# A change to a kernel

A Trainium2 kernel in Tile. Each change is traced through the code before it is run; then its result is given, and at the end why.

## The inputs

From the reference program:

~~~python
kernel_name = 'mk_macaron_d1_jaxref_r8_b676f5'
~~~

The reference program's inputs, by name, type and shape:

~~~text
L0_attn_x: float32 [8, 1024, 128]
L0_attn_W_q: float32 [512, 128]
L0_attn_W_k: float32 [512, 128]
L0_attn_W_v: float32 [128, 128]
L0_attn_W_alpha_w: float32 [512, 128]
L0_attn_W_alpha_b: float32 [512]
L0_attn_W_o: float32 [128, 128]
L0_ffn_q_node_w: float32 [15, 128]
L0_ffn_q_node_b: float32 [15]
L0_ffn_q_w1: float32 [16, 128, 64]
L0_ffn_q_b1: float32 [16, 64]
L0_ffn_q_w2: float32 [16, 64, 128]
L0_ffn_q_b2: float32 [16, 128]
L0_ffn_k_node_w: float32 [15, 128]
L0_ffn_k_node_b: float32 [15]
L0_ffn_k_w1: float32 [16, 128, 64]
L0_ffn_k_b1: float32 [16, 64]
L0_ffn_k_w2: float32 [16, 64, 128]
L0_ffn_k_b2: float32 [16, 128]
L0_ffn_v_node_w: float32 [15, 128]
L0_ffn_v_node_b: float32 [15]
L0_ffn_v_w1: float32 [16, 128, 64]
L0_ffn_v_b1: float32 [16, 64]
L0_ffn_v_w2: float32 [16, 64, 128]
L0_ffn_v_b2: float32 [16, 128]
~~~

## The kernel

This version passes the check below.

~~~python
import math
from contextlib import ExitStack
import concourse.bass as bass
import concourse.tile as tile
from concourse import mybir
from concourse.bass import ds
from concourse._compat import with_exitstack
F32 = mybir.dt.float32
F32R = mybir.dt.float32r
F16 = mybir.dt.float16
BF16 = mybir.dt.bfloat16
I32 = mybir.dt.int32
AF = mybir.ActivationFunctionType
ALU = mybir.AluOpType
AX = mybir.AxisListType
PSUM = bass.MemoryType.PSUM
DRAM = bass.MemoryType.DRAM
SYNC = mybir.DependencyInfo(mybir.DependencyClass.Sync, mybir.DependencyReason.DATA)
NOSYNC = mybir.DependencyInfo(mybir.DependencyClass.NoSync, mybir.DependencyReason.DATA)
PE = mybir.EngineType.PE
SP = mybir.EngineType.SP
P = 128
D = 128
S = 1024
TB = S // P
GB = 2
GT = GB * TB
NP = 3
NL = 16
HW = 64
NLP = NP * NL
NT = GT + NL - 1
NH = 8
DH = 64
EPS_LN = 1e-5
ONE_EPS = 1.0 + 1e-8
NEG = -3.0e38
MAGIC = 12582912.0
XS = 1024.0
WHY = "leaf numbers are clamped to 0..15 when they are computed"
C_ID, C_REQ, C_RM, C_LI, C_J, C_PB, C_TRI, C_PATH = 0, 128, 176, 224, 240, 241, 242, 370
NCON, NCONST = 242, 418
TRACE = []
TCARGS = dict(schedule_with_timeline_sim=True)
GBUF = 3
HB = 2
@with_exitstack
def macaron(ctx: ExitStack, tc: tile.TileContext, a: dict, NB: int = 8):
    nc = tc.nc
    x_in, out = a["x"], a["out"]
    NG = NB // GB
    NTOK = NB * TB
    def pool(name, bufs, **kw):
        return ctx.enter_context(tc.tile_pool(name=name, bufs=bufs, **kw))
    cp = pool("const", 1)
    drp = pool("dram", 1, space=DRAM)
    nc.scalar.preload_act_table_set("natural_log_exp_and_others")
    x_sb = cp.tile([P, NTOK, D], F32, name="x_sb")
    xv = x_in.rearrange("b (t p) d -> p (b t) d", p=P)
    con = cp.tile([P, NCON], F32, name="con")
    nc.sync.dma_start(con, a["con"][:, :NCON])
    for b in range(NB):
        nc.scalar.dma_start(x_sb[:, b * TB : (b + 1) * TB, :], xv[:, b * TB : (b + 1) * TB, :])
    ident = con[:, C_ID : C_ID + P]
    tri = cp.tile([P, P], BF16, name="tri")
    path = cp.tile([NLP, NLP], BF16, name="path")
    with tc.tile_pool(name="prep0", bufs=1) as pp:
        tmp = pp.tile([P, NCONST - NCON], F32, name="tmp")
        nc.sync.dma_start(tmp, a["con"][:, NCON:])
        nc.vector.tensor_copy(tri, tmp[:, C_TRI - NCON : C_TRI - NCON + P])
        nc.vector.tensor_copy(path, tmp[:NLP, C_PATH - NCON : C_PATH - NCON + NLP])
    ones = cp.tile([P, P], BF16, name="ones")
    nc.vector.memset(ones, 1.0)
    req = con[:, C_REQ : C_REQ + NLP]
    rmask = con[:, C_RM : C_RM + NLP]
    epsc = cp.tile([P, 1], F32, name="epsc")
    nc.vector.memset(epsc, EPS_LN)
    nodew = cp.tile([P, NLP], F32, name="nodew")
    nodeb = cp.tile([NLP, 1], F32, name="nodeb")
    b1s = cp.tile([NLP, HW], F32, name="b1s")
    w2 = cp.tile([P, NLP * D], F32, name="w2")
    w1d = drp.tile([NLP * P, 2 * HW], F16, name="w1d")
    nc.sync.dma_start(nodew, a["nodew"])
    nc.sync.dma_start(nodeb, a["nodeb"])
    nc.sync.dma_start(b1s, a["b1"])
    nc.vector.memset(w2[HW:P, :], 0.0)
    nc.sync.dma_start(w2[: HW + 1, :], a["w2"])
    nc.vector.tensor_scalar_mul(nodew, nodew, 1.0 / XS)
    with tc.tile_pool(name="prep", bufs=1) as pp:
        w1 = pp.tile([P, NLP, HW], F32, name="w1")
        nc.sync.dma_start(w1, a["w1"].rearrange("l d h -> d l h"))
        amax = pp.tile([P, 1], F32, name="amax")
        nc.vector.tensor_reduce(amax, w1, AX.XY, ALU.max, apply_absolute_value=True)
        gmax = pp.tile([P, 1], F32, name="gmax")
        from concourse import bass_isa
        nc.gpsimd.partition_all_reduce(gmax, amax, P, bass_isa.ReduceOp.max)
        nc.vector.tensor_scalar_max(gmax, gmax, 2.0**-60)
        p2 = pp.tile([P, 1], F32, name="p2")
        nc.vector.tensor_scalar(p2.bitcast(I32), gmax.bitcast(I32), 0x7F800000, None, ALU.bitwise_and)
        sw = pp.tile([P, 1], F32, name="sw")
        nc.vector.reciprocal(sw, p2)
        nc.vector.tensor_scalar_mul(sw, sw, 2.0**14)
        w1s = pp.tile([P, NLP, HW], F32, name="w1s")
        nc.vector.tensor_scalar(w1s, w1, sw, None, ALU.mult)
        w1hl = pp.tile([P, NLP, 2, HW], F16, name="w1hl")
        nc.scalar.copy(w1hl[:, :, 0, :], w1s)
        nc.vector.tensor_tensor(w1hl[:, :, 1, :], w1s, w1hl[:, :, 0, :], ALU.subtract)
        nc.sync.dma_start(
            w1d.rearrange("(l p) f -> p l f", p=P), w1hl.rearrange("p l k h -> p l (k h)")
        )
        nc.vector.tensor_scalar(b1s, b1s, sw[:NLP], XS, ALU.mult, ALU.mult)
        isw = pp.tile([P, 1], F32, name="isw")
        nc.vector.tensor_scalar_mul(isw, p2, 2.0**-14 / XS)
        nc.vector.memset(isw[HW:P], 1.0)
        nc.vector.tensor_scalar(w2[:, : 2 * NL * D], w2[:, : 2 * NL * D], isw, None, ALU.mult)
        nc.vector.tensor_scalar(w2[:, 2 * NL * D :], w2[:, 2 * NL * D :], isw, 0.5, ALU.mult, ALU.mult)
    wqka = cp.tile([P, 3, 2, NH * DH], F32R, name="wqka")
    bal = cp.tile([P, NH * DH], F32R, name="bal")
    onel = cp.tile([P, P], F32R, name="onel")
    wv = cp.tile([P, 2, D], F32R, name="wv")
    wo = cp.tile([P, D], F32, name="wo")
    nc.sync.dma_start(wo, a["wo"])
    with tc.tile_pool(name="prep2", bufs=1) as pp:
        wf = pp.tile([P, 3, NH * DH], F32, name="wf")
        nc.sync.dma_start(wf, a["wqka"].rearrange("k d h -> d k h"))
        for k in range(3):
            nc.scalar.copy(wqka[:, k, 0, :], wf[:, k, :])
            nc.vector.tensor_tensor(wqka[:, k, 1, :], wf[:, k, :], wqka[:, k, 0, :].bitcast(F32), ALU.subtract)
        wvf = pp.tile([P, D], F32, name="wvf")
        nc.sync.dma_start(wvf, a["wv"])
        nc.scalar.copy(wv[:, 0, :], wvf)
        nc.vector.tensor_tensor(wv[:, 1, :], wvf, wv[:, 0, :].bitcast(F32), ALU.subtract)
        bf = pp.tile([P, NH * DH], F32, name="bf")
        nc.vector.memset(bf, 0.0)
        nc.sync.dma_start(bf[0:1, :], a["ba"])
        nc.sync.dma_start(bf[32:33, :], a["ba"])
        bh = pp.tile([P, NH * DH], F32R, name="bh")
        nc.vector.tensor_copy(bh, bf)
        nc.vector.tensor_copy(bal, bf)
        nc.vector.tensor_tensor(bal[32:64, :], bf[32:64, :], bh[32:64, :].bitcast(F32), ALU.subtract)
        of = pp.tile([P, P], F32, name="of")
        nc.vector.memset(of, 0.0)
        nc.vector.memset(of[0:1, :], 1.0)
        nc.vector.memset(of[32:33, :], 1.0)
        nc.vector.tensor_copy(onel, of)
    NSETS = 2
    xsd = [[drp.tile([NT * P, 2 * D], F16, name=f"xsd{s}{p}") for p in range(NP)] for s in range(NSETS)]
    ysd = [[drp.tile([NT * P, D], F32, name=f"ysd{s}{p}") for p in range(NP)] for s in range(NSETS)]
    zero = cp.tile([P, 2 * D], F16, name="zero")
    nc.vector.memset(zero, 0.0)
    for s in range(NSETS):
        for p in range(NP):
            nc.scalar.dma_start(
                xsd[s][p].rearrange("(t p) f -> p t f", p=P),
                zero[:, None, :].broadcast_to([P, NT, 2 * D]),
            )
    NHID = 4
    hid = [cp.tile([P, P], F32, name=f"hid{i}") for i in range(NHID)]
    for h in hid:
        nc.vector.memset(h, 0.0)
        nc.vector.memset(h[HW : HW + 1, :], 1.0)
    hid_n = [0]
    sm = pool("small", 4)
    lnp = pool("ln", 2)
    rtp = pool("route", 2)
    ffp = pool("ff", 2)
    wp = pool("w1", 8)
    ynp = pool("yn", 1)
    atp = pool("att", 1)
    at2 = pool("att2", 2)
    sbp = pool("stb", 1)
    sb2 = pool("stb2", 2)
    psS = pool("psS", 1, space=PSUM)
    psT = pool("psT", 2, space=PSUM)
    psM = pool("psM", 4, space=PSUM)
    def ln_stats(b, w):
        st = lnp.tile([P, TB, 6], F32, name=f"st{w}")
        mv = lnp.tile([P, TB, 2], F32, name=f"mv{w}")
        for i in range(TB):
            nc.vector.bn_stats(st[:, i, :], x_sb[:, b * TB + i, :])
            nc.vector.bn_aggr(mv[:, i, :], st[:, i, :])
        ve = lnp.tile([P, TB], F32, name=f"ve{w}")
        nc.vector.tensor_scalar_add(ve, mv[:, :, 1], EPS_LN)
        r = lnp.tile([P, TB], F32, name=f"r{w}")
        nc.scalar.activation(r, ve, AF.Ln)
        nc.scalar.activation(r, r, AF.Exp, scale=-0.5)
        t = lnp.tile([P, TB], F32, name=f"t{w}")
        for _ in range(2):
            nc.vector.tensor_tensor(t, r, r, ALU.mult)
            nc.vector.tensor_tensor(t, t, ve, ALU.mult)
            nc.vector.tensor_scalar(t, t, -0.5, 1.5, ALU.mult, ALU.add)
            nc.vector.tensor_tensor(r, r, t, ALU.mult)
        return mv, r
    sorted_, scatters = {}, {}
    def ffn_sort(g, st_):
        oh = rtp.tile([P, GT, NLP], BF16, name="oh")
        xhs = []
        for bi in range(GB):
            b = g * GB + bi
            mv, r = ln_stats(b, "s")
            rx = lnp.tile([P, TB], F32, name="rx")
            nc.vector.tensor_scalar_mul(rx, r, XS)
            xh = rtp.tile([P, TB, 2 * D], F16, name="xh")
            xhs.append(xh)
            cnt = psM.tile([P, TB, NLP], F32, name="cnt", tag="m")
            for hf in range(2):
                xs = lnp.tile([P, 4, D], F32, name="xs")
                for i in range(4):
                    t = hf * 4 + i
                    nc.vector.tensor_scalar(
                        xs[:, i, :], x_sb[:, b * TB + t, :], mv[:, t, 0:1], rx[:, t : t + 1], ALU.subtract, ALU.mult
                    )
                xhh = xh[:, hf * 4 : hf * 4 + 4, :]
                nc.scalar.copy(xhh[:, :, :D], xs)
                nc.vector.tensor_tensor(xhh[:, :, D:], xs, xhh[:, :, :D], ALU.subtract)
                pt = psM.tile([P, 4, P], F32, name="pt", tag="m")
                for i in range(4):
                    nc.tensor.transpose(pt[:, i, :], xs[:, i, :], ident)
                xT = lnp.tile([P, 4 * P], F32, name="xT", bufs=1)
                nc.scalar.copy(xT, pt)
                sc = psM.tile([NLP, 4 * P], F32, name="sc", tag="m")
                nc.tensor.matmul(sc, lhsT=nodew, rhs=xT, start=True, stop=True)
                bits = lnp.tile([NLP, 4, P], BF16, name="bits", bufs=1)
                nc.vector.tensor_scalar(bits, sc, nodeb, 0.0, ALU.add, ALU.is_ge)
                for i in range(4):
                    nc.tensor.matmul(cnt[:, hf * 4 + i, :], lhsT=bits[:, i, :], rhs=path, start=True, stop=True)
                yield
            nc.vector.tensor_tensor(
                oh[:, bi * TB : (bi + 1) * TB, :],
                cnt,
                req[:, None, :].broadcast_to([P, TB, NLP]),
                ALU.is_equal,
            )
        s8 = [rtp.tile([P, NLP], BF16, name=f"s8_{bi}") for bi in range(GB)]
        with nc.allow_low_precision("counts up to 8"):
            for bi in range(GB):
                nc.vector.tensor_reduce(
                    s8[bi], oh[:, bi * TB : (bi + 1) * TB, :].rearrange("p t l -> p l t"), AX.X, ALU.add
                )
        tot = psM.tile([P, NLP], F32, name="tot", tag="m")
        for bi in range(GB):
            nc.tensor.matmul(tot, lhsT=ones, rhs=s8[bi], start=(bi == 0), stop=(bi == GB - 1))
        nt = rtp.tile([P, NLP], F32, name="nt")
        nc.vector.tensor_scalar(nt, tot, 1.0 / P, (P - 1) / (2.0 * P), ALU.mult, ALU.add)
        nc.vector.tensor_scalar(nt, nt, MAGIC, None, ALU.add)
        nc.vector.tensor_scalar(nt, nt, MAGIC, None, ALU.subtract)
        end = rtp.tile([P, NLP], F32, name="end")
        nc.vector.tensor_tensor_scan(end, rmask, nt, 0.0, ALU.mult, ALU.add)
        base = rtp.tile([P, NLP], F32, name="base")
        nc.vector.tensor_tensor(base, end, nt, ALU.subtract)
        nc.vector.tensor_scalar(base, base, float(P), -1.0, ALU.mult, ALU.add)
        pos = rtp.tile([P, GT, NP], I32, name="pos", bufs=4)
        for bi in range(GB):
            ohb = oh[:, bi * TB : (bi + 1) * TB, :]
            cum = psM.tile([P, TB, NLP], F32, name="cum", tag="m")
            nc.tensor.matmul(cum, lhsT=tri, rhs=ohb, start=True, stop=False)
            for bj in range(bi):
                nc.tensor.matmul(
                    cum, lhsT=ones, rhs=s8[bj][:, None, :].broadcast_to([P, TB, NLP]), start=False, stop=False
                )
            for i in range(TB - 1):
                n = TB - 1 - i
                nc.tensor.matmul(
                    cum[:, i + 1 :, :],
                    lhsT=ones,
                    rhs=ohb[:, i : i + 1, :].broadcast_to([P, n, NLP]),
                    start=False,
                    stop=(n == 1),
                )
            w = rtp.tile([P, TB, NLP], F32, name="slot_w", bufs=1)
            nc.vector.tensor_tensor(w, cum, base[:, None, :].broadcast_to([P, TB, NLP]), ALU.add)
            nc.vector.tensor_tensor(w, w, ohb, ALU.mult)
            pf = rtp.tile([P, TB, NP], F32, name="pf")
            nc.vector.tensor_reduce(pf, w.rearrange("p t (k l) -> p t k l", l=NL), AX.X, ALU.add)
            nc.vector.tensor_copy(pos[:, bi * TB : (bi + 1) * TB, :], pf)
            yield
        NR = NP * 32
        le = rtp.tile([NR, NL], F32, name="le")
        for p in range(NP):
            q = slice(32 * p, 32 * p + 32)
            nc.vector.tensor_scalar(
                le[q], end[q, p * NL : (p + 1) * NL], con[q, C_J : C_J + 1], None, ALU.is_le
            )
        leaf = rtp.tile([NR, 1], F32, name="leaf")
        nc.vector.tensor_reduce(leaf, le, AX.X, ALU.add)
        nc.vector.tensor_scalar(leaf, leaf, float(NL - 1), con[:NR, C_PB : C_PB + 1], ALU.min, ALU.add)
        toh = rtp.tile([NR, NLP], F32, name="toh")
        nc.vector.tensor_scalar(toh, iota48[:NR], leaf, None, ALU.is_equal)
        pr = psM.tile([P, 3 * NR], F32, name="pr", tag="m")
        nc.tensor.transpose(pr[:NLP, :NR], toh, ident[:NR, :NR])
        tohT = rtp.tile([NLP, NR], F32, name="tohT")
        nc.vector.tensor_copy(tohT, pr[:NLP, :NR])
        nc.tensor.matmul(pr[:HW, NR : 2 * NR], lhsT=b1s, rhs=tohT, start=True, stop=True)
        b1c = rtp.tile([HW, NR], F32, name="b1c")
        nc.vector.tensor_copy(b1c, pr[:HW, NR : 2 * NR])
        nc.tensor.matmul(pr[:1, 2 * NR : 3 * NR], lhsT=leaf, rhs=ident[:NR, :NR], start=True, stop=True)
        lrow = rtp.tile([1, NR], I32, name="lrow")
        nc.vector.tensor_scalar_mul(lrow, pr[:1, 2 * NR : 3 * NR], float(P))
        sorted_[g] = (pos, b1c, lrow)
        yield
        for p in range(NP):
            sc = []
            for i in range(GT):
                ins = nc.gpsimd.indirect_dma_start(
                    out=xsd[st_][p],
                    out_offset=bass.IndirectOffsetOnAxis(ap=pos[:, i, p : p + 1], axis=0),
                    in_=xhs[i // TB][:, i % TB, :],
                    in_offset=None,
                )
                if i > 1:
                    tc.declare_no_dep(ins.ins, sc[-1], reason="distinct rows")
                    tc.add_manual_dep(ins.ins, sc[0].name, NOSYNC, reason="scatter order")
                sc.append(ins.ins)
            scatters[g, p] = sc
            yield
    iota48 = cp.tile([P, NLP], F32, name="iota48")
    for p in range(NP):
        nc.vector.tensor_scalar_add(iota48[:, p * NL : (p + 1) * NL], con[:, C_LI : C_LI + NL], float(p * NL))
    def ffn_tiles(g, st_):
        pos, b1c, lrow = sorted_[g]
        XC = 8
        def load(p, c0):
            nx = min(XC, NT - c0)
            xt = ffp.tile([P, 2, XC * P], F16, name="xt")
            for k in range(2):
                ld = nc.sync.dma_start_transpose(
                    xt[:, k, : nx * P], xsd[st_][p][c0 * P : (c0 + nx) * P, k * D : (k + 1) * D]
                )
                for ins in scatters[g, p]:
                    tc.add_manual_dep(ld.ins, ins.name, SYNC, reason="sorted rows")
            return xt
        def leaves(p, j0, nq, engine):
            col = 32 * p + j0
            return nc.values_load_multi_w_load_instructions(
                lrow[0:1, col : col + nq],
                engines=[engine],
                min_val=0,
                max_val=(NLP - 1) * P,
                skip_runtime_bounds_check_because=WHY,
            )[1]
        def layer1(p, j0, nq, xt, q0):
            vs = leaves(p, j0, nq, SP)
            p1 = psM.tile([HW, 4, P], F32, name="p1", tag="m")
            for j in range(nq):
                w = wp.tile([P, 2 * HW], F16, name="w")
                nc.sync.dma_start(w, w1d[ds(vs[j], P), :])
                s = slice((q0 + j) * P, (q0 + j + 1) * P)
                nc.tensor.matmul(p1[:, j, :], lhsT=w[:, :HW], rhs=xt[:, 0, s], start=True, stop=False)
                nc.tensor.matmul(p1[:, j, :], lhsT=w[:, :HW], rhs=xt[:, 1, s], start=False, stop=False)
                nc.tensor.matmul(p1[:, j, :], lhsT=w[:, HW:], rhs=xt[:, 0, s], start=False, stop=True)
            return p1
        def layer2(p, j0, nq, p1):
            vp = leaves(p, j0, nq, PE)
            p2 = psM.tile([P, 4, D], F32, name="p2", tag="m")
            for j in range(nq):
                h = hid[hid_n[0] % NHID]
                hid_n[0] += 1
                col = 32 * p + j0 + j
                nc.scalar.activation(h[:HW, :], p1[:, j, :], AF.Relu, bias=b1c[:, col : col + 1])
                nc.tensor.matmul(p2[:, j, :], lhsT=h, rhs=w2[:, ds(vp[j], D)], start=True, stop=True)
            y = ffp.tile([P, 4, D], F32, name="y")
            nc.scalar.copy(y[:, :nq, :], p2[:, :nq, :])
            nc.scalar.dma_start(
                ysd[st_][p][j0 * P : (j0 + nq) * P, :].rearrange("(t p) f -> p t f", p=P), y[:, :nq, :]
            )
        before = None
        for p in range(NP):
            for c0 in range(0, NT, XC):
                xt = load(p, c0)
                for q0 in range(0, min(XC, NT - c0), 4):
                    j0 = c0 + q0
                    nq = min(4, NT - j0)
                    p1 = layer1(p, j0, nq, xt, q0)
                    if before:
                        layer2(*before)
                    before = (p, j0, nq, p1)
                    yield
        layer2(*before)
    def ffn_gather(p, bi, st_, pos):
        yn = ynp.tile([P, TB, D], F32, name=f"yn{p}", bufs=2 if p == 2 else 1)
        for i in range(TB):
            nc.gpsimd.indirect_dma_start(
                out=yn[:, i, :],
                out_offset=None,
                in_=ysd[st_][p],
                in_offset=bass.IndirectOffsetOnAxis(ap=pos[:, bi * TB + i, p : p + 1], axis=0),
            )
        return yn
    def attention(b, store):
        g, bi = divmod(b, GB)
        pos = sorted_[g][0]
        yq, yk, yv = [ffn_gather(p, bi, g % NSETS, pos) for p in range(NP)]
        yield
        qk = []
        for nm, y, sc in (("q", yq, 1.0 / math.sqrt(D)), ("k", yk, None)):
            th = atp.tile([P, S], F32R, name=f"{nm}h")
            tl = atp.tile([P, S], F32R, name=f"{nm}l")
            for hf in range(2):
                pt = psT.tile([P, 4, P], F32, name="ptq", tag="pt")
                for i in range(4):
                    nc.tensor.transpose(pt[:, i, :], y[:, hf * 4 + i, :], ident)
                s = slice(hf * 512, hf * 512 + 512)
                ptf = pt.rearrange("p t d -> p (t d)")
                if sc is None:
                    nc.scalar.copy(th[:, s], ptf)
                    nc.vector.tensor_tensor(tl[:, s], ptf, th[:, s].bitcast(F32), ALU.subtract)
                else:
                    nc.scalar.mul(th[:, s], ptf, sc)
                    nc.vector.scalar_tensor_tensor(
                        tl[:, s], ptf, sc, th[:, s].bitcast(F32), ALU.mult, ALU.subtract
                    )
            qk.append((th, tl))
        yield
        (qh, ql), (kh, kl) = qk
        def scores(i):
            qs = slice(i * P, (i + 1) * P)
            sc = psS.tile([P, S], F32, name="sc_s")
            for hf in range(2):
                ks = slice(hf * 512, hf * 512 + 512)
                for n, (l, r) in enumerate(((qh, kh), (qh, kl), (ql, kh))):
                    nc.tensor.matmul(sc[:, ks], lhsT=l[:, qs], rhs=r[:, ks], start=(n == 0), stop=(n == 2))
            return sc
        sc = scores(0)
        for i in range(TB):
            mx = sm.tile([P, 1], F32, name="mx")
            nc.vector.tensor_reduce(mx, sc, AX.X, ALU.max, negate=True)
            pe = at2.tile([P, S], F32, name="pe")
            rs = sm.tile([P, 1], F32, name="rs")
            nc.scalar.activation(pe, sc, AF.Exp, bias=mx, accum_out=rs)
            ri = sm.tile([P, 1], F32, name="ri")
            nc.vector.reciprocal(ri, rs)
            if i + 1 < TB:
                sc = scores(i + 1)
            pTs = []
            for hf in range(2):
                pT = at2.tile([P, 4, P], F32, name="pT")
                pTs.append(pT)
                pt = psT.tile([P, 4, P], F32, name="ptp", tag="pt")
                for j in range(4):
                    c = hf * 4 + j
                    nc.tensor.transpose(pt[:, j, :], pe[:, c * P : (c + 1) * P], ident)
                nc.scalar.copy(pT, pt)
            o = psT.tile([P, D], F32, name="o", tag="pt")
            for c in range(TB):
                nc.tensor.matmul(o, lhsT=pTs[c // 4][:, c % 4, :], rhs=yv[:, c, :], start=(c == 0), stop=(c == TB - 1))
            xt = x_sb[:, b * TB + i, :]
            nc.vector.scalar_tensor_tensor(xt, o, ri, xt, ALU.mult, ALU.add)
            yield
        if store:
            nc.sync.dma_start(
                out[b].rearrange("(t p) d -> p t d", p=P), x_sb[:, b * TB : (b + 1) * TB, :]
            )
    gd = drp.tile([NB * NH, S], F32, name="gd")
    HS = S // 2
    NR = GB * NH
    half = {}
    def mixer_rows(g, hf, bi, vps, ws):
        stats, vl = half[g]["stats"], half[g]["vl"]
        b = g * GB + bi
        vp, w = vps[bi], ws[bi]
        mv, r = stats[bi]
        t0 = hf * 4
        xs = lnp.tile([P, 4, D], F32, name="xs")
        for i in range(4):
            nc.vector.tensor_scalar(
                xs[:, i, :],
                x_sb[:, b * TB + t0 + i, :],
                mv[:, t0 + i, 0:1],
                r[:, t0 + i : t0 + i + 1],
                ALU.subtract,
                ALU.mult,
            )
        pt = psM.tile([P, 4, P], F32, name="pt", tag="m")
        for i in range(4):
            nc.tensor.transpose(pt[:, i, :], xs[:, i, :], ident)
        ptf = pt.rearrange("p t d -> p (t d)")
        hh = sbp.tile([P, 4 * P], F32R, name="hh", bufs=HB)
        nc.scalar.copy(hh, ptf)
        hl = sbp.tile([P, 4 * P], F32R, name="hl", bufs=HB)
        nc.vector.tensor_tensor(hl, ptf, hh.bitcast(F32), ALU.subtract)
        pv = psM.tile([P, 4 * P], F32, name="pv", tag="m")
        nc.tensor.matmul(pv, lhsT=wv[:, 0, :], rhs=hh, start=True, stop=False)
        nc.tensor.matmul(pv, lhsT=wv[:, 0, :], rhs=hl, start=False, stop=False)
        nc.tensor.matmul(pv, lhsT=wv[:, 1, :], rhs=hh, start=False, stop=True)
        nc.vector.tensor_scalar(vp, pv, 0.0, 2e-8, ALU.is_ge, ALU.mult)
        nc.vector.scalar_tensor_tensor(vp, vp, -1e-8, pv, ALU.add, ALU.add)
        nc.vector.tensor_tensor(w[:, 1:], vp[:, : HS - 1], vp[:, 1:], ALU.subtract)
        if hf == 0:
            nc.vector.memset(w[:, 0:1], 0.0)
            nc.vector.tensor_copy(vl[:, bi : bi + 1], vp[:, HS - 1 :])
        else:
            nc.vector.tensor_tensor(w[:, 0:1], vl[:, bi : bi + 1], vp[:, 0:1], ALU.subtract)
        return hh, hl
    def mixer_front(g, hf):
        if hf == 0:
            half[g] = dict(stats=[ln_stats(g * GB + bi, "m") for bi in range(GB)])
            half[g]["vl"] = sb2.tile([P, GB], F32, name="vl")
        ab = sb2.tile([P, 4, 64], F32, name="ab")
        nc.gpsimd.memset(ab, 0.0)
        vps = [sb2.tile([P, HS], F32, name=f"vp{bi}") for bi in range(GB)]
        ws = [sb2.tile([P, HS], F32, name=f"w{bi}") for bi in range(GB)]
        half[g, hf] = ab, vps, ws
        nxt = mixer_rows(g, hf, 0, vps, ws)
        for bi in range(GB):
            hh, hl = nxt
            for i in range(4):
                ts_ = slice(i * P, (i + 1) * P)
                pss = {}
                for k in (1, 2, 0):
                    pk = psM.tile([P, NH * DH], F32, name=f"pk{k}", tag="m")
                    nc.tensor.matmul(pk, lhsT=hh[:, ts_], rhs=wqka[:, k, 0, :], start=True, stop=False)
                    nc.tensor.matmul(pk, lhsT=hh[:, ts_], rhs=wqka[:, k, 1, :], start=False, stop=False)
                    nc.tensor.matmul(pk, lhsT=hl[:, ts_], rhs=wqka[:, k, 0, :], start=False, stop=(k < 2))
                    if k == 2:
                        nc.tensor.matmul(pk, lhsT=onel, rhs=bal, start=False, stop=True)
                    pss[k] = pk
                kk = sb2.tile([P, NH * DH], F32, name="kk")
                nc.scalar.copy(kk, pss[1])
                nc.vector.tensor_tensor(kk, pss[0], kk, ALU.mult)
                nc.vector.tensor_reduce(
                    ab[:, i, 32 + bi * NH : 32 + (bi + 1) * NH],
                    kk.rearrange("p (h d) -> p h d", d=DH),
                    AX.X,
                    ALU.add,
                )
                e = sb2.tile([P, NH * DH], F32, name="e")
                rl = sb2.tile([P, NH * DH], F32, name="rl", tag="kk")
                nc.scalar.activation(e, pss[2], AF.Abs)
                nc.scalar.activation(rl, pss[2], AF.Relu)
                nc.scalar.activation(e, e, AF.Exp, scale=-1.0)
                nc.scalar.activation(e, e, AF.Ln, bias=1.0)
                nc.vector.tensor_tensor(e, rl, e, ALU.add)
                nc.vector.tensor_reduce(
                    ab[:, i, bi * NH : (bi + 1) * NH],
                    e.rearrange("p (h d) -> p h d", d=DH),
                    AX.X,
                    ALU.add,
                )
                if i == 1 and bi + 1 < GB:
                    nxt = mixer_rows(g, hf, bi + 1, vps, ws)
                yield
    def mixer_back(g, hf):
        ab, vps, ws = half[g, hf]
        hs = slice(hf * HS, (hf + 1) * HS)
        pt = psM.tile([64, 4, P], F32, name="pab", tag="m")
        for i in range(4):
            nc.tensor.transpose(pt[:, i, :], ab[:, i, :], ident)
        ar = sbp.tile([NR, HS], F32, name="ar")
        br = sbp.tile([NR, HS], F32, name="br")
        nc.scalar.mul(ar, pt[:NR].rearrange("p t d -> p (t d)"), -1.0)
        nc.scalar.mul(br, pt[32 : 32 + NR].rearrange("p t d -> p (t d)"), DH**-0.5)
        if hf == 0:
            half[g]["dl"] = sb2.tile([P, GB * NH], F32, name="dl")
            half[g]["mR"] = sb2.tile([NR, 2], F32, name="mR")
            nc.vector.memset(half[g]["mR"][:, 0:1], NEG)
            nc.vector.memset(half[g]["mR"][:, 1:2], 0.0)
        dl, mR = half[g]["dl"], half[g]["mR"]
        m = R = sbp.tile([NR, HS + 1], F32, name="m")
        nc.vector.tensor_copy(m[:, 0:1], mR[:, 0:1])
        nc.vector.tensor_tensor_scan(m[:, 1:], ar, br, mR[:, 0:1], ALU.add, ALU.max)
        nc.vector.tensor_tensor(ar, ar, m[:, :HS], ALU.add)
        nc.vector.tensor_tensor(ar, ar, m[:, 1:], ALU.subtract)
        nc.vector.tensor_tensor(br, br, m[:, 1:], ALU.subtract)
        nc.scalar.activation(ar, ar, AF.Exp)
        nc.scalar.activation(br, br, AF.Exp)
        nc.vector.tensor_copy(mR[:, 0:1], m[:, HS:])
        nc.vector.tensor_copy(R[:, 0:1], mR[:, 1:2])
        nc.vector.tensor_tensor_scan(R[:, 1:], ar, br, mR[:, 1:2], ALU.mult, ALU.add)
        nc.vector.tensor_copy(mR[:, 1:2], R[:, HS:])
        nc.vector.reciprocal(br, R[:, 1:])
        nc.vector.scalar_tensor_tensor(ar, ar, ONE_EPS, R[:, :HS], ALU.mult, ALU.mult)
        nc.vector.tensor_tensor(ar, ar, br, ALU.mult)
        nc.sync.dma_start(gd[g * NR : (g + 1) * NR, hs], ar)
        yield
        for bi in range(GB):
            b = g * GB + bi
            acc = vps[bi]
            for h in range(NH):
                r = g * NR + bi * NH + h
                gb = sb2.tile([P, HS], F32, name="gb", bufs=GBUF)
                nc.sync.dma_start(gb, gd[r : r + 1, hs].broadcast_to([P, HS]))
                last = dl[:, bi * NH + h : bi * NH + h + 1]
                nc.vector.tensor_tensor_scan(gb, ws[bi], gb, 0.0 if hf == 0 else last, ALU.add, ALU.mult)
                if hf == 0:
                    nc.scalar.copy(last, gb[:, HS - 1 :])
                if h == 0:
                    nc.vector.scalar_tensor_tensor(acc, acc, float(NH), gb, ALU.mult, ALU.add)
                else:
                    nc.vector.tensor_tensor(acc, acc, gb, ALU.add)
                if h % 2:
                    yield
            po = psM.tile([P, 4, D], F32, name="po", tag="m")
            for i in range(4):
                nc.tensor.matmul(po[:, i, :], lhsT=acc[:, i * P : (i + 1) * P], rhs=wo, start=True, stop=True)
            xt = x_sb[:, b * TB + hf * 4 : b * TB + hf * 4 + 4, :]
            nc.vector.tensor_tensor(xt, po, xt, ALU.add)
    def chain(*gens):
        for g in gens:
            yield from g
    def att(g, last):
        for bi in range(GB):
            yield from attention(g * GB + bi, last)
    def mark(name):
        TRACE.append((len(nc.cur_bb.bb.instructions), name))
    def together(parts):
        todo = []
        for n, (name, a0, a1, count, gen) in enumerate(parts):
            todo += [(a0 + (a1 - a0) * (k + 0.5) / count, n, k == count - 1) for k in range(count)]
        for _, n, end in sorted(todo):
            name, gen = parts[n][0], parts[n][4]
            mark(name)
            next(gen, None)
            if end and next(gen, 0) != 0:
                raise ValueError(f"{name} has more steps than planned")
    plan = []
    for g in range(NG):
        st = g % NSETS
        plan += [
            (f"S{g}", g, g + 1, 11, ffn_sort(g, st)),
            (f"F{g}", g + 1, g + 2, 25, ffn_tiles(g, st)),
            (f"T{g}", g + 2, g + 3, 21, att(g, False)),
            (f"X{g}", g + 3, g + 3.5, 9, mixer_front(g, 0)),
            (f"X{g}", g + 3.5, g + 4, 9, mixer_front(g, 1)),
            (f"Y{g}", g + 3.5, g + 4, 10, mixer_back(g, 0)),
            (f"Y{g}", g + 4, g + 4.5, 10, mixer_back(g, 1)),
            (f"S{g}'", g + 4.5, g + 5.2, 11, ffn_sort(g, st)),
            (f"F{g}'", g + 5.2, g + 6.2, 25, ffn_tiles(g, st)),
            (f"T{g}'", g + 6.2, g + 7.2, 21, att(g, True)),
        ]
    together(plan)
def _constants():
    import numpy as np
    c = np.zeros((P, NCONST), np.float32)
    c[:, C_ID : C_ID + P] = np.eye(P)
    c[:, C_TRI : C_TRI + P] = np.triu(np.ones((P, P)))
    for l in range(NL):
        n = 0
        need = 0
        for depth in range(4):
            bit = (l >> (3 - depth)) & 1
            for p in range(NP):
                c[p * NL + n, C_PATH + p * NL + l] = 1.0 if bit else -1.0
            need += bit
            n = 2 * n + 1 + bit
        for p in range(NP):
            c[:, C_REQ + p * NL + l] = need
    c[:, C_RM : C_RM + NLP] = 1.0
    c[:, C_RM : C_RM + NLP : NL] = 0.0
    c[:, C_LI : C_LI + NL] = np.arange(NL)
    c[:, C_J] = np.arange(P) % 32
    c[:, C_PB] = np.minimum(np.arange(P) // 32, NP - 1) * NL
    return c
def _lay_out(i):
    import numpy as np
    f = {k: np.asarray(v) for k, v in i.items()}
    pre = ["L0_ffn_q_", "L0_ffn_k_", "L0_ffn_v_"]
    def cat(name):
        return np.concatenate([f[p + name] for p in pre], 0)
    nw = np.zeros((NP, NL, D), np.float32)
    nb = np.zeros((NP, NL, 1), np.float32)
    for k, p in enumerate(pre):
        nw[k, : NL - 1] = f[p + "node_w"]
        nb[k, : NL - 1, 0] = f[p + "node_b"]
    w2b = np.concatenate([cat("w2"), cat("b2")[:, None, :]], 1)
    arrays = {
        "x": f["L0_attn_x"],
        "con": _constants(),
        "nodew": nw.reshape(NLP, D).T,
        "nodeb": nb.reshape(NLP, 1),
        "w1": cat("w1"),
        "b1": cat("b1"),
        "w2": w2b.transpose(1, 0, 2).reshape(HW + 1, NLP * D),
        "wqka": np.stack([f["L0_attn_W_q"].T, f["L0_attn_W_k"].T, f["L0_attn_W_alpha_w"].T]),
        "ba": f["L0_attn_W_alpha_b"].reshape(1, NH * DH),
        "wv": f["L0_attn_W_v"].T,
        "wo": f["L0_attn_W_o"].T,
    }
    return {k: np.ascontiguousarray(v) for k, v in arrays.items()}
def kernel(**inputs):
    import concourse.bacc as bacc
    from concourse.bass_utils import run_bass_kernel_spmd
    nc = bacc.Bacc("TRN2", target_bir_lowering=False, num_devices=1)
    arrays = _lay_out(inputs)
    aps = {
        k: nc.dram_tensor(f"in_{k}", v.shape, mybir.dt.from_np(v.dtype), kind="ExternalInput").ap()
        for k, v in arrays.items()
    }
    shape = arrays["x"].shape
    aps["out"] = nc.dram_tensor("out_x", shape, F32, kind="ExternalOutput").ap()
    with tile.TileContext(nc) as tc:
        macaron(tc, aps, NB=shape[0])
    r = run_bass_kernel_spmd(nc, [{f"in_{k}": v for k, v in arrays.items()}], core_ids=[0])
    return r.results[0]["out_x"]
~~~

## The check

Each version is built for the chip and then run in the instruction-level simulator with its race detector on. The run must end, and the outputs must be finite and agree with the reference within bounds. A version can fail by a data race, a semaphore race, a deadlock, NaN or inf, wrong values, a read of memory that it has not written, or a refusal by the build. The simulator fills memory that was never written with NaN and refuses most reads of bytes that still belong to an earlier tile. Tile gives a tile its slot at its first write; tiles of one tag take their slots in the order in which the code first writes them, while other ready work may be reordered; a deadlock over slots is found when the kernel is built.

## Change 1, to the kernel above

~~~diff
--- before.py
+++ after.py
@@ -42,8 +42,8 @@
 NCON, NCONST = 242, 418
 TRACE = []
 TCARGS = dict(schedule_with_timeline_sim=True)
-GBUF = 3
-HB = 2
+GBUF = 4
+HB = 1
 @with_exitstack
 def macaron(ctx: ExitStack, tc: tile.TileContext, a: dict, NB: int = 8):
     nc = tc.nc
~~~

### Trace

1. The diff has one hunk with two constants.
   - `GBUF = 3` becomes 4. It sets the slots of tag `gb` in `sb2`, `[P, HS]` F32, written by the broadcast load in `mixer_back`.
   - `HB = 2` becomes 1. It sets the slots of tags `hh` and `hl` in `sbp`, `[P, 4 * P]` F32R, written in `mixer_rows` and read by the matmuls in `mixer_front`.
   - Engines, shapes, indices and PSUM pools are untouched.

2. Space. One `gb` slot is 512 × 4 = 2048 bytes per partition, so `gb` grows by 2048. `hh` and `hl` each lose one slot of 512 × 4 = 2048 bytes, 4096 together. The net is 2048 bytes fewer, so no allocation refusal arises from this hunk.

3. `gb` with four slots. For h = 0..7 the load writes `gb`, the scan writes it in place from `ws[bi]`, then `acc` reads it. At hf = 0 `nc.scalar.copy(last, gb[:, HS - 1 :])` also reads it. h = 0, 1, 2, 3 take four slots and h = 4 reuses that of h = 0, whose last readers come earlier in the code than the load of h = 4. For h = 7 the slot of h = 3 is reused in the same way. The tile dependencies carry those readers, and each trip still writes all 512 columns first. The extra slot only permits one more load ahead.

4. `hh` and `hl` with one slot, first trip of `mixer_front(g, 0)`. `nxt = mixer_rows(g, hf, 0, vps, ws)` writes hh#0 by `nc.scalar.copy(hh, ptf)` and hl#0 by the subtract. At bi = 0, i = 0 and i = 1, the nine matmuls per trip on pk1, pk2, pk0 read columns 0..127 and 128..255 of hh#0 and hl#0.

5. Middle trip. After the work of i = 1, `if i == 1 and bi + 1 < GB:` holds, since GB = 2. It calls `mixer_rows(g, hf, 1, vps, ws)`. That writes hh#1 and hl#1 while i = 2 and i = 3 of bi = 0 have yet to read `hh[:, ts_]` at columns 256..511 of hh#0. With two slots both generations live together. With one, the first write of hh#1 must wait for the release of hh#0, and a release depends on all accessors, including the matmuls of i = 2 and 3.

6. Can those matmuls simply be scheduled ahead of the copy into hh#1? They do not read hh#1, and other ready work may be reordered. What decides it is where their outputs go. Each `pk` is `psM.tile([P, NH * DH], F32, name=f"pk{k}", tag="m")`, and tag `m` has four slots shared with the `pt` and `pv` of `mixer_rows`.

7. First writes under tag `m` in code order from that point are: pt#1 (the transposes of xs), pv#1 (`nc.tensor.matmul(pv, lhsT=wv[:, 0, :], rhs=hh, start=True, stop=False)`), then pk1, pk2, pk0 of i = 2, then those of i = 3. Tiles of one tag are first written in that order. So pk1 of i = 2 cannot be first written before pv#1 is, even if a bank stands free.

8. Following the chain: pv#1's first write reads hh#1. hh#1's first write needs the only `hh` slot, thus the release of hh#0. The release needs pk1, pk2 and pk0 of i = 2 and 3, which read hh#0. Those need their first writes under tag `m`, behind pv#1. The cycle is closed. `hl` repeats it: pv#1's second matmul reads hl#1, and hl#0 is still due at `lhsT=hl[:, ts_]`.

9. Could a different interleaving of the generators break it? `mixer_rows` for bi = 1 is called before the `yield` of i = 1, and i = 2 follows in a later step. Pieces of S, F or Y placed in between add more tag `m` tiles but do not move pk of i = 2 ahead of pv#1. The last trip, bi = 1, has no prefetch and adds nothing. The cycle exists in every group and both halves.

10. Other outcomes. No stale or overwritten hh#0 data can be read, because the wait on the slot is tracked; the same wait is what never ends. The Trainium skill does not say in which order tiles of one tag are first written; the rule about first-write order in the check decides it. The `gb` change and the space total give no competing fault. The forecast is a slot deadlock found in the build, between `hh` in `sbp` and tag `m` in `psM`, certain on every schedule.

Verdict before the run: it deadlocks (chance of passing: 4 in 100).

### Result

The version deadlocked.

~~~text
DeadlockException: Deadlock detected!
Tile ab_7943 (needed by I-7944, InstMemset from kernel.py::499) is waiting for a slot of tag 'ab' (without tag= or offset=, a tile's tag is its name) of pool 'stb2' (bufs=2); all of that tag's slots are held by ab_4807, ab_6329.
Tile mR_12263 (needed by I-12264, InstMemset from kernel.py::555) is waiting for a slot of tag 'mR' (without tag= or offset=, a tile's tag is its name) of pool 'stb2' (bufs=2); all of that tag's slots are held by mR_6310, mR_9311.
Tile w_5299 (needed by I-5300, InstDMACopy from kernel.py::346) is waiting for a slot of tag 'w' (without tag= or offset=, a tile's tag is its name) of pool 'w1' (bufs=8); all of that tag's slots are held by w_5064, w_5069, w_5074, w_5079, w_5207, w_5212, w_5217, w_5222.
Tile xt_5538 (needed by I-5539, InstDmaTransposeAnt from kernel.py::326) is waiting for a slot of tag 'xt' (without tag= or offset=, a tile's tag is its name) of pool 'ff' (bufs=2); all of that tag's slots are held by xt_5051, xt_5286.
Tile hh_5038 (needed by I-5039, InstTensorCopy from kernel.py::478) is waiting for a slot of tag 'hh' (without tag= or offset=, a tile's tag is its name) of pool 'stb' (bufs=1); all of that tag's slots are held by hh_4823.
Tile xs_5737 (needed by I-5738, InstTensorScalarPtr from kernel.py::210) is waiting for a slot of tag 'xs' (without tag= or offset=, a tile's tag is its name) of pool 'ln' (bufs=2); all of that tag's slots are held by xs_5150, xs_5491.
Tile mvm_7879 (needed by I-7881, InstBNStatsAggregate from kernel.py::181) is waiting for a slot of tag 'mvm' (without tag= or offset=, a tile's tag is its name) of pool 'ln' (bufs=2); all of that tag's slots are held by mvm_4743, mvm_4775.
If the tiles on a line above must be live at the same time, raise bufs= for their tag or give some of them another tag.
  line 690, in kernel: with tile.TileContext(nc) as tc:
~~~

## Trying a fix

Steps 5 to 8 found it. hh_5038, written by I-5039 at kernel.py::478, waits in pool 'stb' (bufs=1) on hh_4823, set off by `HB = 1`. The prefetch must follow the i = 3 matmuls; this keeps both constants, whereas `HB = 2` would return the freed space.

~~~diff
--- before.py
+++ after.py
@@ -537,5 +537,5 @@
                     ALU.add,
                 )
-                if i == 1 and bi + 1 < GB:
+                if i == 3 and bi + 1 < GB:
                     nxt = mixer_rows(g, hf, bi + 1, vps, ws)
                 yield
~~~

Every reader of the first hh and hl now precedes the next writes in code, so their single slots can be released, and tag m no longer puts pv ahead of the pk tiles that still read them. The yield count stays eight. Statistics, vp, w and vl remain live for the later call, and x_sb rows of the two halves stay disjoint. Space is below the passing version by 2048 bytes. A changed schedule is the remaining risk. Chance of passing: 93 in 100.

The patched version passed the check.

The run confirms that one `hh` and one `hl` slot suffice with the later call, and it passes with `GBUF = 4`, though not on a chip. The patch cures the fault and keeps both constants. It gives up preparing the second block beside the matmuls of i = 2 and 3. "The prefetch must follow the i = 3 matmuls" is too strong: that holds while `pv` and the `pk` tiles share tag `m` and `HB` is 1. `HB = 2` is another place to mend, with `GBUF` back at 3 as before the change.

## Why change 1 failed

The deciding rule is stated in the check: tiles of one tag are first written in the order in which the code writes them. So the remaining `pk` matmuls, though ready, could not pass the earlier-coded `pv`. Before the change the second slot of `HB = 2` protected these lines: `pv` could be written while the old `hh` was still read. `GBUF` plays no part in the cycle.

On a chip. The build stops while the instructions are being ordered, so no program exists and nothing reaches a chip.

The trace in hindsight. The forecast of the trace was right. One side claim is false: step 8 says that `hl` repeats the cycle. The first write of `pv` is the matmul that reads `hh`; the one that reads `hl` comes second, so the first-write order does not make the `pk` tiles wait for `hl`. The `hh` half of step 8 is true and decided it, resting on the code order of step 7. Recounted: nine matmuls per i read `hh` or `hl` (three for each of k = 1, 2 and 0, the `onel` one apart), and the space change is 2048 − 4096 = −2048 bytes per partition. The message does not list `hl` or print the tag `m` edge; that link follows from the code. Its `w`, `xt`, `xs`, `mvm`, `ab` and `mR` lines are likely followers. Step 3 found `gb` harmless: no `gb` tile is among the waiting ones, and the patched version passes with four slots.

To carry over. When a change lowers the bufs of a tag whose next tile is written ahead of the old tile's last readers, check whether those readers' outputs share a tag with an earlier-coded tile whose first write needs the new one.
